# A change to a kernel

A Trainium2 kernel in raw Bass. Each change is traced through the code before it is run; then its result is given, and at the end why.

## The inputs

From the reference program:

~~~python
kernel_name = 'mk_prb_d2_jaxref_r4_b72f57'
~~~

The reference program's inputs, by name, type and shape:

~~~text
L0_attn_x: float32 [4, 512, 512]
L0_attn_Wq: float32 [512, 512]
L0_attn_bq: float32 [512]
L0_attn_Wk: float32 [512, 128]
L0_attn_bk: float32 [128]
L0_attn_Wv: float32 [512, 128]
L0_attn_bv: float32 [128]
L0_attn_Wo: float32 [128, 512]
L0_attn_bo: float32 [512]
L0_ffn_w_gate: float32 [512, 8]
L0_ffn_w1: float32 [8, 512, 1024]
L0_ffn_w3: float32 [8, 512, 1024]
L0_ffn_w2: float32 [8, 1024, 512]
L1_attn_w_qkv: float32 [512, 1536]
L1_attn_w_out: float32 [512, 512]
L1_ffn_w_fc: float32 [1280, 512]
L1_ffn_w_proj: float32 [512, 1280]
~~~

## The kernel

This version passes the check below. Parts that the changes do not touch are left out, as marked.

~~~python
from contextlib import ExitStack
import concourse.bass as bass
from concourse import mybir
F32 = mybir.dt.float32
F32R = mybir.dt.float32r
BF16 = mybir.dt.bfloat16
I32 = mybir.dt.int32
ACT = mybir.ActivationFunctionType
ALU = mybir.AluOpType
AX = mybir.AxisListType.X
P = 128
BATCH, SEQ, D = 4, 512, 512
TOKENS = BATCH * SEQ
KC = D // P
RT = SEQ // P
NT = TOKENS // P
HD = 32
HPG = P // HD
EXPERTS, TOPK, INNER = 8, 2, 1024
SOFTCAP = 30.0
HID = 1280
HM = HID // P
EPS = 1e-5
NEG = -1e30
SLOTS = 256
TILES = (TOPK * TOKENS + EXPERTS * (SLOTS - 1)) // SLOTS
FEWEST = -(-TOPK * TOKENS // SLOTS)
NSLOT = TILES * SLOTS
SC = NSLOT // P
CH = 4
CW = INNER // CH
CSUB = CW // P
UPW = KC * CW
CHW = 2 * UPW + CSUB * D
def chain(eng, sem, start):
    count = [0]
    def link(ins):
        count[0] += 1
        ins.then_inc(sem, 1)
        eng.wait_ge(sem, start + count[0])
    return link
def repeat(eng, n, body):
    body(0, True)
    with eng.Fori(1, n) as i:
        body(i, False)
def turns(eng, turn):
    turn(0, True, False)
    with eng.Fori(1, BATCH - 1) as i:
        turn(i, False, False)
    turn(BATCH - 1, False, True)
def one(ap, i, pattern):
    return ap[bass.ds(i, 1)].rearrange(pattern)
def build(nc, x, wq, bq, wk, bk, wv, bv, wo, bo, w_gate, w1, w3, w2, w_qkv, w_out, w_fc, w_proj, cos, sin, out):
    ctx = ExitStack()
    def dram(name, shape, dt=F32):
        return nc.dram_tensor(name, shape, dt).ap()
# ... lines 57 to 63 left out
    def sb(stack, name, shape, dt=F32, side="left"):
        return stack.enter_context(nc.sbuf_tensor(name, shape, dt, side=side))
    def ps(stack, name, shape, dt=F32):
        return stack.enter_context(nc.psum_tensor(name, shape, dt))
    def sem(name):
        return ctx.enter_context(nc.semaphore(name))
    stage_done = sem("stage_done")
    passed = sem("passed")
    def settle(eng):
        eng.sem_inc(passed, 1)
    def end(eng):
        eng.drain().then_inc(stage_done, 1)
    def begin(eng, k):
        if k:
            eng.wait_ge(stage_done, 5 * k)
# ... lines 79 to 121 left out
    SLABS = 8
    def ternary_signs(eng, low):
        link = chain(eng, sign_step, 0)
        width = HM * D // SLABS
        for m in range(2):
            raw_, sign = (t[:, m].rearrange("p a b -> p (a b)") for t in (tern_raw, tern_sign))
            for n in range(SLABS):
                c = slice(n * width, (n + 1) * width)
                link(eng.tensor_scalar(low[:], raw_[:, c], thr[:, m, 1:2], None, ALU.is_lt))
                link(eng.tensor_scalar(raw_[:, c], raw_[:, c], thr[:, m, 0:1], None, ALU.is_gt))
                link(eng.tensor_tensor(sign[:, c], raw_[:, c], low[:], ALU.subtract))
    def sign_block(k, c):
        m, n = divmod(k, HM)
        if m == 0:
            return tern_sign[:, 0, n, c * P:(c + 1) * P]
        flat = tern_sign[:, 1].rearrange("p a b -> p (a b)")
        return flat[:, c * HID + n * P:c * HID + (n + 1) * P]
    def sign_slice(k):
        m, n = divmod(k, HM)
        if m == 0:
            return fcT[:, :, n * P:(n + 1) * P]
        return projT[:, n, :].rearrange("p (c q) -> p c q", c=KC)
    LN_STEPS = 8
    def norm_buffers(stack, name):
        return dict(stats=sb(stack, name + "_stats", [P, RT, 6]), mv=sb(stack, name + "_mv", [P, RT, 2]),
                    var=sb(stack, name + "_var", [P, RT]), rstd=sb(stack, name + "_rstd", [P, RT]),
                    tmp=sb(stack, name + "_tmp", [P, RT]))
    def statistics(dve, src, ln, t):
        return dve.bn_stats(ln["stats"][:, t, :], src[:, t, :])
# ... lines 151 to 165 left out
    def normed(dve, src, dst, ln):
        for t in range(RT):
            last = dve.tensor_scalar(dst[:, t, :], src[:, t, :], ln["mv"][:, t, 0:1], ln["rstd"][:, t:t + 1],
                                     ALU.subtract, ALU.mult)
        return last
    def rows(ap):
        return ap.rearrange("(k p) n -> p k n", p=P)
    def weights0(W, strips, st):
        G = 4
# ... lines 175 to 184 left out
        def sp(eng):
            eng.dma_start(rq[:], rows(wq)).then_inc(w_in0, 16)
            eng.dma_start(rk[:], rows(wk)).then_inc(w_in0, 16)
            eng.dma_start(rv[:], rows(wv)).then_inc(w_in0, 16)
            eng.dma_start(rwo[:], wo).then_inc(w_in0, 16)
            row = "(o n) -> o n"
# ... lines 191 to 196 left out
        def pool(eng):
# ... lines 198 to 201 left out
            for r, s in ((rq[:].rearrange("p k n -> p (k n)"), qsum[:].rearrange("p k n -> p (k n)")),
                         (braw[:, 0:D], bsum[:])):
                heads = r.rearrange("p (h g d) -> p h g d", g=G, d=HD)
                total = s.rearrange("p (h d) -> p h d", d=HD)
                link(eng.tensor_tensor(total, heads[:, :, 0, :], heads[:, :, 1, :], ALU.add))
                for g in (2, 3):
                    link(eng.tensor_tensor(total, total, heads[:, :, g, :], ALU.add))
            def split_turned(src, name):
                a_hi, a_lo, b_hi, b_lo = (W[f"{name}{v}_{s}"] for v in "AB" for s in ("hi", "lo"))
                def halves(t):
                    flat = t[:].rearrange("p k n -> p (k n)") if len(t.shape) == 3 else t[:]
                    return flat.rearrange("p (h two i) -> p h two i", two=2, i=HD // 2)
                pairs = src.rearrange("p (h i two) -> p h two i", two=2, i=HD // 2)
# ... lines 215 to 220 left out
            def split(src, hi, lo):
                link(eng.tensor_copy(hi, src))
                link(eng.tensor_tensor(lo, src, hi.bitcast(F32), ALU.subtract))
# ... lines 224 to 234 left out
    def norm_stage(weights):
# ... lines 236 to 260 left out
        def x_of(b):
            return xin[:, bass.ds(b, 1)].rearrange("p a t d -> p (a t) d")
        def pool(eng):
            constants(eng)
            eng.iota(token[:], pattern=[[P, NT]], base=0, channel_multiplier=1,
                     allow_small_or_imprecise_dtypes=True)
            attend["pool"](eng)
# ... lines 268 to 273 left out
            def turn(b, first):
                eng.wait_ge(xn_ready, b + 1)
                eng.dma_start(one(xn_b, b, "a p t d -> (a p) t d"), xn[:]).then_inc(xn_stored, 16)
                eng.wait_ge(xtl_done, KC * b + KC)
                for s, t in enumerate((xth, xtl)):
                    eng.dma_start(one(xt0_d[s], b, "a p n -> (a p) n"),
                                  t[:].bitcast(F32).rearrange("p k n -> p (k n)")).then_inc(xt_stored, 16)
# ... lines 281 to 286 left out
        def act(eng):
            def root(b):
                eng.wait_ge(ln_step, LN_STEPS * b + 3)
                nc.scalar.activation(ln["rstd"][:], ln["var"][:], ACT.Sqrt).then_inc(sqrt_done, 1)
            def turn(b, first, last):
# ... lines 292 to 296 left out
                for k in range(KC):
                    eng.wait_ge(xt_done, KC * b + k + 1)
                    nc.scalar.copy(xth[:, k, :], xt_ps[:, k, :]).then_inc(xth_done, 1)
                eng.wait_ge(lgT_done, b + 1)
                if not first:
                    eng.wait_ge(lg_done, b)
                nc.scalar.copy(lgT[:], lgT_ps[0:EXPERTS, :]).then_inc(lgT_copied, 1)
                eng.wait_ge(lg_done, b + 1)
                nc.scalar.copy(logits[:].rearrange("p t e -> p (t e)")[:, bass.ds(b * (RT * EXPERTS), RT * EXPERTS)],
                               lg_ps[:]).then_inc(lg_copied, 1)
            root(0)
# ... lines 308 to 328 left out
            def stats(b):
                for t in range(RT):
                    last = statistics(eng, x_of(b), ln, t)
                layer_norm(eng, ln, ln_step, LN_STEPS * b, sqrt_done, b + 1, last)
# ... lines 333 to 344 left out
        def pe(eng):
            eng.wait_ge(const_done, 10)
            def turn(b, first, last):
# ... lines 348 to 354 left out
                if first:
                    eng.wait_ge(wg_split, 2)
                else:
                    eng.wait_ge(lgT_copied, b)
                for k in range(KC):
# ... lines 360 to 374 left out
    def route_stage():
# ... lines 376 to 405 left out
        def pool(eng):
            eng.iota(e_iota[:], pattern=[[0, NT], [1, EXPERTS]], base=0, channel_multiplier=0,
                     allow_small_or_imprecise_dtypes=True)
            eng.iota(e_below[:], pattern=[[0, NT], [1, EXPERTS]], base=-EXPERTS, channel_multiplier=0,
                     allow_small_or_imprecise_dtypes=True)
            eng.iota(steps[:], pattern=[[0, EXPERTS], [SLOTS, EXPERTS]], base=0, channel_multiplier=0,
                     allow_small_or_imprecise_dtypes=True)
            eng.iota(tile_i[:], pattern=[[1, TILES + 1], [0, EXPERTS]], base=0, channel_multiplier=0,
                     allow_small_or_imprecise_dtypes=True).then_inc(iota_done, 1)
        def act(eng):
            nc.scalar.activation(probs[:], logits[:], ACT.Tanh, scale=1.0 / SOFTCAP).then_inc(tanh_done, 1)
            eng.wait_ge(exp_ready, 1)
            nc.scalar.activation(probs[:], work[:], ACT.Exp, scale=SOFTCAP).then_inc(exp_done0, 1)
            for m in range(2):
                eng.wait_ge(tern_in[m], 16)
                for n in range(HM):
                    nc.scalar.activation(magnitude[:, n % 2], tern_raw[:, m, n], ACT.Abs,
                                         accum_out=sums[:, m, n:n + 1]).then_inc(abs_done, 1)
                    if HM * m + n:
                        eng.wait_ge(abs_done, HM * m + n)
        def pe(eng):
            eng.wait_ge(ahead_done, 1)
            flat = ahead[:].rearrange("p t e -> p (t e)")
            eng.matmul(rank_ps[:], before_b[:], chosen[:].rearrange("p t e -> p (t e)"), start=True, stop=False)
            eng.matmul(rank_ps[:], ones_b[:], flat[:, 0:NT * EXPERTS], start=False, stop=True)
            eng.matmul(count_ps[:], ones_b[:], flat[:, NT * EXPERTS:], start=True, stop=True).then_inc(rank_done, 1)
            eng.wait_ge(tot_done, 1)
            eng.matmul(tot_ps[:], ones[:], tot[:], start=True, stop=True).then_inc(sum_done, 1)
        def dve(eng):
            link = chain(eng, r_step, 0)
            def over_e(ap):
                return ap.unsqueeze(2).to_broadcast(shape)
# ... lines 438 to 489 left out
            eng.tensor_scalar(thr[:, :, 1], mean[:], -0.7, None, ALU.mult).then_inc(thr_done, 1)
        return dict(sp=lambda eng: early["xtl0"](eng), pool=pool, act=act, dve=dve, pe=pe)
    def expert_stage():
        st = ExitStack()
# ... lines 494 to 514 left out
        def last_of(eng):
            return eng.value_load(before_last[0:1, 0:1], min_val=FEWEST - 2, max_val=TILES - 2) + 1
        def between(eng, end_, turn):
            with eng.Fori(1, TILES) as i:
                with eng.If(i < end_):
                    turn(i)
# ... lines 521 to 524 left out
        def load(eng, e, c):
            r = c % 2
            for n, w in enumerate((w1_c, w3_c)):
                eng.dma_start(raw[:, r, n * UPW:(n + 1) * UPW].rearrange("p (k j) -> p k j", k=KC),
                              one(w, e, "a p k i -> (a p) k i")[:, :, c * CW:(c + 1) * CW]).then_inc(w_in[r], 16)
            eng.dma_start(raw[:, r, 2 * UPW:CHW].rearrange("p (s d) -> p s d", s=CSUB),
                          one(w2_c, e, "a c p s d -> (a c) p s d")[c]).then_inc(w_in[r], 16)
        def first_chunks(eng):
            e = eng.value_load(tile_expert[0:1, 0:1], min_val=0, max_val=EXPERTS - 1)
            for c in range(2):
                load(eng, e, c)
        early["experts"] = first_chunks
        def sp(eng):
            last = last_of(eng)
            def turn(i, first):
                e = eng.value_load(tile_expert[0:1, bass.ds(i, 1)], min_val=0, max_val=EXPERTS - 1)
                for c in range(CH):
                    if first and c < 2:
                        continue
                    eng.wait_ge(wlo_done, CH * i + c - 1)
                    load(eng, e, c)
            turn(0, True)
            between(eng, last + 1, lambda i: turn(i, False))
        def pool(eng):
            last = last_of(eng)
            def turn(i, first):
                if not first:
                    eng.wait_ge(xs_t, i)
                eng.tensor_copy(xidx[:], slot_token[:, bass.ds(2 * i, 2)]).then_inc(idx_done, 1)
                eng.wait_ge(idx_done, i + 1)
                settle(eng)
                for h in range(2):
                    eng.indirect_dma_start(out=xg[:, h, :], out_offset=None, in_=xn_d,
                                           in_offset=bass.IndirectOffsetOnAxis(ap=xidx[:, h:h + 1], axis=0)
                                           ).then_inc(x_in, 16)
                eng.wait_ge(x_in, 32 * i + 32)
            turn(0, True)
            between(eng, last + 1, lambda i: turn(i, False))
        def act(eng):
            def split(i, c):
                g, s, r = CH * i + c, c % CH, c % 2
                eng.wait_ge(w_in[r], 48 * (2 * i + c // 2 + 1))
                if not (isinstance(g, int) and g < CH):
                    eng.wait_ge(used, g - CH + 1)
                nc.scalar.copy(whi[:, s, :], raw[:, r, :]).then_inc(whi_done, 1)
            def xs_hi(i):
                eng.wait_ge(xs_t, i + 1)
                nc.scalar.copy(xth[:], x_ps[:]).then_inc(xsh_done, 1)
            def turn(i, first, last=False):
                for c in range(CH):
# ... lines 575 to 585 left out
            def y_rows(i, first):
                eng.wait_ge(used, CH * i + CH)
                nc.scalar.copy(ysb[:], y_ps[:]).then_inc(y_copied, 1)
                eng.wait_ge(y_copied, i + 1)
                eng.dma_start(one(y_t, i, "a p h d -> (a p) h d"), ysb[:]).then_inc(y_stored, 16)
# ... lines 591 to 594 left out
            def middle(i):
                turn(i, False)
                eng.wait_ge(y_stored, 16 * i)
                settle(eng)
# ... lines 599 to 605 left out
        def dve(eng):
            def split(i, c):
                g, s, r = CH * i + c, c % CH, c % 2
                eng.wait_ge(whi_done, g + 1)
                eng.tensor_tensor(wlo[:, s, :], raw[:, r, :], whi[:, s, :].bitcast(F32), ALU.subtract).then_inc(wlo_done, 1)
            def xs_lo(i):
                eng.wait_ge(xsh_done, i + 1)
                eng.tensor_tensor(xtl[:], x_ps[:], xth[:].bitcast(F32), ALU.subtract).then_inc(xsl_done, 1)
# ... lines 614 to 634 left out
            last = last_of(eng)
            between(eng, last, lambda i: turn(i, False))
            turn(last, False, last=True)
        def pe(eng):
            def rows_t(i, first):
                eng.wait_ge(x_in, 32 * i + 32)
                if not first:
                    eng.wait_ge(xsl_done, i)
                for k in range(KC):
                    for h in range(2):
                        last = eng.transpose(x_ps[:, k, h * P:(h + 1) * P], xg[:, h, k * P:(k + 1) * P], ident[:])
                last.then_inc(xs_t, 1)
# ... lines 647 to 693 left out
            last = last_of(eng)
            between(eng, last, lambda i: turn(i, False))
            turn(last, False, last=True)
        return dict(sp=sp, pool=pool, act=act, dve=dve, pe=pe)
    def mlp_stage(W):
# ... lines 699 to 701 left out
        WH = 2 * D
# ... lines 703 to 731 left out
        def x1_of(b):
            return x1[:, bass.ds(b, 1)].rearrange("p a t d -> p (a t) d")
        def w_half(t, b, h):
            return t[:, bass.ds(b, 1), h * WH:(h + 1) * WH].rearrange("p k n -> p (k n)")
        def sp(eng):
            def load_x(b):
                eng.dma_start(x1_of(b), one(r0_b, b, "a p t d -> (a p) t d")).then_inc(r0_in, 16)
            def load_w(b):
                eng.dma_start(raw[:, 0, :], one(qkv_k, b, "a p n -> (a p) n")[:, 0:WH]).then_inc(w_in1[0], 16)
                eng.dma_start(raw[:, 1, 0:D], one(qkv_k, b, "a p n -> (a p) n")[:, WH:]).then_inc(w_in1[1], 16)
                eng.dma_start(raw[:, 1, D:], one(out_k, b, "a p n -> (a p) n")).then_inc(w_in1[1], 16)
            def store_xt(b):
                eng.wait_ge(xtl_done, KC * b + KC)
                for s, t in enumerate((xth, xtl)):
                    eng.dma_start(one(xt1_d[s], b, "a p n -> (a p) n"),
                                  t[:].bitcast(F32).rearrange("p k n -> p (k n)")).then_inc(xt_stored, 16)
            def turn(b, first, last):
                if not last:
# ... lines 750 to 752 left out
                    store_xt(b + 1)
                else:
                    eng.wait_ge(xt_done, KC * BATCH)
                    eng.wait_ge(wlo_done, 2 * BATCH)
# ... lines 757 to 782 left out
            def gathered(b):
                for t in range(RT):
                    eng.wait_ge(yg_in[t], 16 * TOPK * (b + 1))
            def turn(b, first, last):
                if not last:
                    gather(b + 1)
                    gathered(b + 1)
                    settle(eng)
# ... lines 791 to 793 left out
        def act(eng):
            def root(b):
                eng.wait_ge(ln_step, LN_STEPS * b + 3)
                nc.scalar.activation(ln["rstd"][:], ln["var"][:], ACT.Sqrt).then_inc(sqrt_done, 1)
            def xt_hi(b, first=False):
                if not first:
                    eng.wait_ge(xt_stored, 32 * b)
                    eng.wait_ge(hid_done, HM * b)
                for k in range(KC):
                    eng.wait_ge(xt_done, KC * b + k + 1)
                    nc.scalar.copy(xth[:, k, :], xt_ps[k % 2][:]).then_inc(xth_done, 1)
            def turn(b, first, last):
                for m in range(HM):
# ... lines 807 to 814 left out
                    if m < 2:
                        h = m
                        eng.wait_ge(w_in1[h], 16 * (h + 1) * (b + 1))
                        nc.scalar.copy(w_half(W["hi"], b, h), raw[:, h, :]).then_inc(whi_done, 1)
                    if m == 6 and not last:
                        root(b + 1)
# ... lines 821 to 838 left out
            def moments(b, last):
                layer_norm(eng, ln, ln_step, LN_STEPS * b, sqrt_done, b + 1, last)
            def xt_lo(b, first=False):
                if not first:
                    eng.wait_ge(xt_stored, 32 * b)
                    eng.wait_ge(hid_done, HM * b)
                for k in range(KC):
                    eng.wait_ge(xth_done, KC * b + k + 1)
                    eng.tensor_tensor(xtl[:, k, :], xt_ps[k % 2][:], xth[:, k, :].bitcast(F32),
                                      ALU.subtract).then_inc(xtl_done, 1)
# ... lines 849 to 881 left out
        def pe(eng):
            def x_transposed(b, ks, first=False):
                eng.wait_ge(xn_ready, b + 1)
                for k in ks:
                    if not (first and k < 2):
                        eng.wait_ge(xtl_done, KC * b + k - 1)
                    for t in range(RT):
                        last = eng.transpose(xt_ps[k % 2][:, t * P:(t + 1) * P], xn[:, t, k * P:(k + 1) * P], ident[:])
                    last.then_inc(xt_done, 1)
            def turn(b, first, last):
                def hidden(m):
                    q, g = m % 2, HM * b + m
                    if not (first and m < 2):
                        eng.wait_ge(relu_done, g - 1)
                    for k in range(KC):
                        if m == 0:
                            eng.wait_ge(xtl_done, KC * b + k + 1)
                        for v in (xth, xtl):
                            end_ = eng.matmul(h_ps[q][:], fcT[:, k, m * P:(m + 1) * P], v[:, k, :],
                                              start=(k == 0 and v is xth), stop=(k == KC - 1 and v is xtl))
                    end_.then_inc(hid_done, 1)
                hidden(0)
                for m in range(HM):
# ... lines 905 to 907 left out
                    if not last and m >= HM - 2:
                        x_transposed(b + 1, (0, 1) if m == HM - 2 else (2, 3))
                    eng.wait_ge(hlo_done, HM * b + m + 1)
                    if m == 0 and not first:
# ... lines 912 to 920 left out
    WIDTH = [P * (i + 1) for i in range(RT)]
    ORDER = [3, 2, 0, 1]
    BANK_END = [0, 2, 2, 3]
    S_AT = [896, 1024, 512, 0]
    T_WIDTH = [SEQ - P * k for k in range(RT)]
    T_AT = [0, 512, 1024, 896]
    TRI = sum(WIDTH)
    def attention_stage(L, W, V_strip, groups, per_body, per_batch, rotated, xt_d, res_d, dst_d):
        NH = 4 * groups
        HB = 4 * per_body
        bodies = groups // per_body
        batches_per_body = per_body // per_batch if per_body >= per_batch else 1
        VW = P * per_batch
        XB = 1
        n_ = lambda t: f"{t}_{L}"
        st = ExitStack()
        if rotated:
            pth, ptl = (sb(st, n_(t), [P, 2, TRI], F32R) for t in ("pt_hi", "pt_lo"))
        xth = sb(st, n_("axt_hi"), [P, XB, KC, SEQ], F32R)
        xtl = sb(st, n_("axt_lo"), [P, XB, KC, SEQ], F32R)
        if V_strip is None:
            V_strip = strips(st, L)
        stacked = not rotated
        if stacked:
            plain = {w: sb(st, n_(w + "_hi_lo"), [P, 2, SEQ], F32R) for w in "qk"}
            stack = {w: sb(st, n_(w + "_stack"), [3 * HD, 2, HPG, SEQ], F32R) for w in "qk"}
            moved = {w: dram(n_(w + "_moved"), (P, 2, SEQ)) for w in "qk"}
            STACK = dict(q=(0, 0, 1), k=(0, 1, 0))
            moved_out = {w: sem(n_(w + "_moved_out")) for w in "qk"}
            stack_in = {w: sem(n_(w + "_stack_in")) for w in "qk"}
        else:
            qh, ql, kh, kl = (sb(st, n_(t), [P, 2, SEQ], F32R) for t in ("q_hi", "q_lo", "k_hi", "k_lo"))
        vf = sb(st, n_("v"), [P, RT, VW])
        vh, vl = V_strip
        probs = sb(st, n_("p"), [P, 2, TRI])
        if not rotated:
            pth, ptl = (sb(st, n_(t), [P, 2, TRI], F32R) for t in ("pt_hi", "pt_lo"))
        nmax = sb(st, n_("nmax"), [P, 2, RT])
        rsum = sb(st, n_("rsum"), [P, 2, RT, HPG])
        rinv = sb(st, n_("rinv"), [P, RT, HPG])
        oraw = sb(st, n_("o_raw"), [P, SEQ])
        on = sb(st, n_("o_rows"), [P, RT, P])
        oth = sb(st, n_("ot_hi"), [P, per_batch, SEQ], F32R)
        otl = sb(st, n_("ot_lo"), [P, per_batch, SEQ], F32R)
        res = sb(st, n_("res"), [P, 2, D])
        if rotated:
            ra, rb, rot = (sb(st, n_(t), [P, SEQ]) for t in ("ra", "rb", "rot"))
            low = sb(st, "tern_below", [P, HM * D // SLABS], BF16)
            zero = sb(st, "zero", [P, SLOTS])
            table = sb(st, "table", [SC, P])
            zero_done, table_zero, scattered, table_in, tail_zero = (
                sem(n) for n in ("zero_done", "table_zero", "scattered", "table_in", "tail_zero"))
        s_ps = ps(st, n_("s_ps"), [P, 3 * SEQ])
        t_ps = ps(st, n_("t_ps"), [P, 3 * SEQ])
        o_ps = ps(st, n_("o_ps"), [P, SEQ])
        pj = ps(st, n_("pj"), [P, SEQ])
        st.close()
        (s_done, max_done, exp_done, t_done, th_done, tl_done, pv_done, oraw_done, rinv_done, oh_done,
         vh_done, vl_done, pj_done, pj_free, qh_done, ql_done, ro_done) = (sem(n_(t)) for t in (
             "s_done", "max_done", "exp_done", "t_done", "th_done", "tl_done", "pv_done", "oraw_done", "rinv_done",
             "oh_done", "vh_done", "vl_done", "pj_done", "pj_free", "qh_done", "ql_done", "ro_done"))
        strips_zero = sem(n_("strips_zero"))
        xt_in = [sem(n_(f"axt_in{i}")) for i in range(XB)]
        res_in = [sem(n_(f"res_in{i}")) for i in range(2)]
        stored = [sem(n_(f"stored{i}")) for i in range(2)]
        SIGNS_AT = {5: 1, 7: 1, 8: 3, 9: 1, 11: 1, 12: 3, 13: 3, 14: 3, 15: 2, 16: 2}
        def jobs(s):
            out_ = []
            g, left = divmod(s - 6, HPG)
            ended = left == 0 and 0 <= g < groups
            if ended:
                out_ += [("rows", g, 0)]
            for back, parts in ((7, (0, 1)), (8, (2,)), (9, (3,))):
                g, left = divmod(s - back, 4)
                if left == 0 and 0 <= g < groups and (g + 1) % per_batch == 0:
                    out_ += [("out", g, t) for t in parts]
            g, j = s // 4 + 1, s % 4
            if 0 <= g < groups:
                fresh = g % per_batch == 0
                if rotated:
                    out_ += {0: [], 1: [("qA", g, 0), ("qB", g, 0)], 2: [("kA", g, 0), ("kB", g, 0)],
                             3: [("v", g, RT - 1)]}[j]
                else:
                    out_ += {0: [("q", g, 0)], 1: [("k", g, 0)], 2: [("v", g, 0), ("v", g, 1)] if fresh else [],
                             3: [("v", g, 2), ("v", g, 3)] if fresh else []}[j]
            if ended:
                out_ += [("back", (s - 6) // HPG, 0)]
            if rotated:
                before = sum(n for t, n in SIGNS_AT.items() if t < s)
                out_ += [("sign", before + n, 0) for n in range(SIGNS_AT.get(s, 0))]
                if s == NH:
                    out_ += [("table", 0, 0)]
            return out_
        number = {}
        for s in range(-4, NH + 6):
            for job in jobs(s):
                number[job] = len(number)
        uses = sum(len(jobs(s)) for s in range(HB, 2 * HB))
        class At:
            def __init__(self, i=None):
                self.i = i
            def __call__(self, value, per_body_):
                return value if self.i is None else value + per_body_ * (self.i - 1)
            def heads(self, v):
                return self(v, HB)
            def tiles(self, v):
                return self(v, RT * HB)
            def groups(self, v, times=1):
                return self(v, times * per_body)
            def jobs(self, v):
                return self(v, uses)
            def batches(self, v, times=1):
                return self(v, times * batches_per_body)
        def run(eng, step):
            for s in range(-4, HB):
                step(eng, s, At())
            if bodies > 2:
                with eng.Fori(1, bodies - 1) as i:
                    for s in range(HB, 2 * HB):
                        step(eng, s, At(i))
            for s in range(HB * (bodies - 1), NH + 6):
                step(eng, s, At())
        def last_out(g):
            before = ("out", g // per_batch * per_batch - 1, RT - 1)
            return number.get(before)
        def pe_jobs(eng, todo, at):
            for job in todo:
                what, g, t = job
                u = number[job]
                b = g // per_batch
                if u:
                    eng.wait_ge(pj_free, at.jobs(u))
                if what in ("q", "qA") and g % per_batch == 0:
                    eng.wait_ge(xt_in[b % XB], at.batches(32 * (b // XB + 1), 32 // XB))
                x_h, x_l = xth[:, b % XB], xtl[:, b % XB]
                if what == "sign":
                    m, n = divmod(g, HM)
                    eng.wait_ge(sign_step, 3 * SLABS * (m + 1))
                    for c in range(KC):
                        last = eng.transpose(pj[:].bitcast(BF16)[:, c * P:(c + 1) * P], sign_block(g, c), ident_b[:])
                    last.then_inc(pj_done, 1)
                    continue
                if what == "table":
                    eng.wait_ge(table_in, 16)
                    eng.transpose(pj[:, 0:SC], table[:], ident[0:SC, 0:SC]).then_inc(pj_done, 1)
                    continue
                if what in ("rows", "back"):
                    if what == "rows":
                        eng.wait_ge(oraw_done, at.groups(g + 1))
                    else:
                        eng.wait_ge(pj_free, at.jobs(number[("rows", g, 0)] + 1))
                    for i in range(RT):
                        src = oraw[:, i * P:(i + 1) * P] if what == "rows" else on[:, i, :]
                        last = eng.transpose(pj[:, i * P:(i + 1) * P], src, ident[:])
                    last.then_inc(pj_done, 1)
                    continue
                if what == "out":
                    eng.wait_ge(pj_free, at.jobs(number[("back", g, 0)] + 1))
                    c = slice(t * P, (t + 1) * P)
                    terms = [(a[:, k, c], w_[:, k, :]) for k in range(per_batch)
                             for a, w_ in ((oth, W["o_hi"]), (oth, W["o_lo"]), (otl, W["o_hi"]))]
                    if rotated:
                        terms += [(W["ones_r"][:, 0:P], W["bo_hi"][:]), (W["ones_r"][:, 0:P], W["bo_lo"][:])]
                    o = pj[:]
                elif what == "v" and rotated:
                    for i in range(RT):
                        c = slice(i * P, (i + 1) * P)
                        terms = [(a[:, k, c], w_[:, k, :]) for k in range(KC)
                                 for a, w_ in ((x_h, W["v_hi"]), (x_h, W["v_lo"]), (x_l, W["v_hi"]))]
                        terms += [(W["ones_r"][:, 0:P], W["bv_hi"][:]), (W["ones_r"][:, 0:P], W["bv_lo"][:])]
                        for n, (a, b_) in enumerate(terms):
                            last = eng.matmul(pj[:, c], a, b_, start=(n == 0), stop=(n == len(terms) - 1))
                    last.then_inc(pj_done, 1)
                    continue
                elif what == "v":
                    c = slice(t * P, (t + 1) * P)
                    terms = [(a[:, k, c], w_[:, k, :]) for k in range(KC)
                             for a, w_ in ((x_h, W["v_hi"]), (x_h, W["v_lo"]), (x_l, W["v_hi"]))]
                    o = pj[:]
                else:
                    w_hi, w_lo = W[what + "_hi"], W[what + "_lo"]
                    c = slice((g % per_batch) * P, (g % per_batch + 1) * P)
                    terms = [(w_[:, k, c], v[:, k, :]) for k in range(KC)
                             for w_, v in ((w_hi, x_h), (w_hi, x_l), (w_lo, x_h))]
                    if rotated:
                        terms += [(W["b" + what + "_hi"][:], W["ones_r"][:]), (W["b" + what + "_lo"][:], W["ones_r"][:])]
                    o = pj[:]
                for n, (a, b_) in enumerate(terms):
                    last = eng.matmul(o, a, b_, start=(n == 0), stop=(n == len(terms) - 1))
                last.then_inc(pj_done, 1)
        def pe_step(eng, s, at):
            if 0 <= s < NH:
                g, j = divmod(s, 4)
                if j == 0:
                    if rotated:
                        eng.wait_ge(ql_done, at.groups(2 * g + 2, 2))
                    else:
                        for w in "qk":
                            eng.wait_ge(stack_in[w], at.groups(48 * (g + 1), 48))
                if s:
                    eng.wait_ge(exp_done, at.tiles(RT * s))
                r = slice(HD * j, HD * (j + 1))
                for i in ORDER:
                    o = s_ps[:, S_AT[i]:S_AT[i] + WIDTH[i]]
                    if stacked:
                        pairs = [(stack["q"][:, g % 2, j], stack["k"][:, g % 2, j])]
                    else:
                        pairs = [(a[r, g % 2], b[r, g % 2]) for a, b in ((qh, kh), (qh, kl), (ql, kh))]
                    for n, (a, b) in enumerate(pairs):
                        eng.matmul(o, a[:, i * P:(i + 1) * P], b[:, 0:WIDTH[i]], start=(n == 0), stop=False)
                    eng.matmul(s_ps[:, S_AT[i] + i * P:S_AT[i] + (i + 1) * P], ident_b[:], mask_b[:],
                               start=False, stop=True).then_inc(s_done, 1)
            pe_jobs(eng, jobs(s)[:1], at)
            m = s - 1
            if 0 <= m < NH:
                eng.wait_ge(exp_done, at.tiles(RT * (m + 1)))
                if m:
                    eng.wait_ge(tl_done, at.heads(m))
                for k in range(RT):
                    for i in range(k, RT):
                        last = eng.transpose(t_ps[:, T_AT[k] + (i - k) * P:T_AT[k] + (i - k + 1) * P],
                                             probs[:, m % 2, S_AT[i] + k * P:S_AT[i] + (k + 1) * P], ident[:])
                last.then_inc(t_done, 1)
            pe_jobs(eng, jobs(s)[1:2], at)
            m = s - 2
            if 0 <= m < NH:
                g, j = divmod(m, 4)
                eng.wait_ge(tl_done, at.heads(m + 1))
                if j == 0 and g:
                    eng.wait_ge(oraw_done, at.groups(g))
                if j % 2 == 0:
                    eng.wait_ge(vl_done, at.groups(2 * g + j // 2 + 1, 2))
                for k in range(RT):
                    o = o_ps[:, k * P:SEQ]
                    c = slice(T_AT[k], T_AT[k] + T_WIDTH[k])
                    for n, (a, b) in enumerate(((vh, pth), (vh, ptl), (vl, pth))):
                        last = eng.matmul(o, a[:, k, j * P:(j + 1) * P], b[:, m % 2, c],
                                          start=(j == 0 and k == 0 and n == 0), stop=(j == 3 and k == 3 and n == 2))
                last.then_inc(pv_done, 1)
            pe_jobs(eng, jobs(s)[2:], at)
        def strip(t, half):
            return t[:, :, 320 * half:320 * (half + 1)].rearrange("p k (j c) -> p k j c", j=2)[:, :, :, 0:HD]
        def v_of(g, half):
            c = (g % per_batch) * P + 2 * HD * half
            return vf[:, :, c:c + 2 * HD].rearrange("p k (j d) -> p k j d", j=2)
        def strips_due(s):
            if s % 2 == 0 and 0 <= s < NH:
                return s // 4, s % 4 // 2
        def scale_of(what):
            return HD ** -0.5 if what[0] == "q" else 1.0
        def act_jobs(eng, todo, at):
            for job in todo:
                what, g, t = job
                if what == "sign":
                    eng.wait_ge(pj_done, at.jobs(number[job] + 1))
                    nc.scalar.copy(sign_slice(g), pj[:].bitcast(BF16)[:, 0:D].rearrange("p (c q) -> p c q", c=KC)
                                   ).then_inc(pj_free, 1)
                    continue
                if what == "back":
                    eng.wait_ge(pj_done, at.jobs(number[job] + 1))
                    if last_out(g) is not None:
                        eng.wait_ge(pj_done, at.jobs(last_out(g) + 1))
                    nc.scalar.copy(oth[:, g % per_batch, :], pj[:]).then_inc(oh_done, 1)
                    continue
                if what[0] not in "qk" or what.endswith("A"):
                    continue
                if stacked:
                    dst = plain[what][:, 0]
                    if g:
                        eng.wait_ge(moved_out[what], at.groups(16 * g, 16))
                else:
                    dst = (qh if what[0] == "q" else kh)[:, g % 2, :]
                if what.endswith("B"):
                    eng.wait_ge(ro_done, at.groups(2 * g + (what[0] == "k") + 1, 2))
                else:
                    eng.wait_ge(pj_done, at.jobs(number[job] + 1))
                if g >= 2 and not stacked:
                    eng.wait_ge(s_done, at.tiles(RT * 4 * (g - 1)))
                nc.scalar.activation(dst, rot[:] if rotated else pj[:], ACT.Copy,
                                     scale=scale_of(what)).then_inc(qh_done, 1)
        def act_step(eng, s, at):
            if 0 <= s < NH:
                q = s % 2
                g, j = divmod(s, HPG)
                if s >= 2:
                    eng.wait_ge(t_done, at.heads(s - 1))
                if g >= 2 and j == 0:
                    eng.wait_ge(rinv_done, at.groups(g - 1))
                for n, i in enumerate(ORDER):
                    eng.wait_ge(max_done, at.tiles(RT * s + BANK_END[n] + 1))
                    c = slice(S_AT[i], S_AT[i] + WIDTH[i])
                    nc.scalar.activation(probs[:, q, c], s_ps[:, c], ACT.Exp, bias=nmax[:, q, i:i + 1],
                                         accum_out=rsum[:, g % 2, i, j:j + 1]).then_inc(exp_done, 1)
            act_jobs(eng, jobs(s)[:1], at)
            m = s - 1
            if 0 <= m < NH:
                eng.wait_ge(t_done, at.heads(m + 1))
                if m >= 2:
                    eng.wait_ge(pv_done, at.heads(m - 1))
                nc.scalar.copy(pth[:, m % 2, :], t_ps[:, 0:TRI]).then_inc(th_done, 1)
            if s % HPG == 1 and 0 <= s - 5 < NH:
                g = (s - 5) // HPG
                eng.wait_ge(pv_done, at.heads(HPG * (g + 1)))
                if g:
                    eng.wait_ge(pj_done, at.jobs(number[("rows", g - 1, 0)] + 1))
                nc.scalar.copy(oraw[:], o_ps[:]).then_inc(oraw_done, 1)
            if strips_due(s):
                g, half = strips_due(s)
                if half == 0:
                    b = g // per_batch
                    eng.wait_ge(pj_free, at.jobs(number[("v", b * per_batch, RT - 1)] + 1))
                if g:
                    eng.wait_ge(pv_done, at.heads(4 * g - 2 + 2 * half))
                elif half == 0 and not rotated:
                    eng.wait_ge(strips_zero, 2)
                nc.scalar.copy(strip(vh, half), v_of(g, half)).then_inc(vh_done, 1)
            act_jobs(eng, jobs(s)[1:], at)
        def dve_jobs(eng, todo, at):
            for job in todo:
                what, g, t = job
                u = number[job]
                b = g // per_batch
                if what == "sign":
                    continue
                if what == "table":
                    eng.wait_ge(pj_done, at.jobs(u + 1))
                    eng.tensor_copy(slot_token[:], pj[:, 0:SC]).then_inc(pj_free, 1)
                elif what == "rows":
                    eng.wait_ge(exp_done, at.tiles(RT * HPG * (g + 1)))
                    if g:
                        eng.wait_ge(pj_free, at.jobs(number[("rows", g - 1, 0)] + 1))
                        eng.wait_ge(pj_done, at.jobs(number[("back", g - 1, 0)] + 1))
                    eng.reciprocal(rinv[:], rsum[:, g % 2]).then_inc(rinv_done, 1)
                    eng.wait_ge(rinv_done, at.groups(g + 1))
                    eng.wait_ge(pj_done, at.jobs(u + 1))
                    eng.tensor_tensor(on[:].rearrange("p i (j d) -> p i j d", d=HD),
                                      pj[:].rearrange("p (i j d) -> p i j d", d=HD, j=HPG),
                                      rinv[:].unsqueeze(3).to_broadcast([P, RT, HPG, HD]), ALU.mult).then_inc(pj_free, 1)
                elif what == "back":
                    eng.wait_ge(oh_done, at.groups(g + 1))
                    eng.tensor_tensor(otl[:, g % per_batch, :], pj[:], oth[:, g % per_batch, :].bitcast(F32),
                                      ALU.subtract).then_inc(pj_free, 1)
                elif what == "v":
                    if g and (t == 0 or rotated):
                        eng.wait_ge(vl_done, at.groups(2 * g, 2))
                    eng.wait_ge(pj_done, at.jobs(u + 1))
                    eng.tensor_copy(vf[:].rearrange("p t n -> p (t n)") if rotated else vf[:, t, :], pj[:]).then_inc(pj_free, 1)
                elif what == "out":
                    eng.wait_ge(pj_done, at.jobs(u + 1))
                    eng.wait_ge(res_in[t % 2], at.batches(16 * (2 * b + t // 2 + 1), 32))
                    eng.tensor_tensor(res[:, t % 2, :], pj[:], res[:, t % 2, :], ALU.add).then_inc(pj_free, 1)
                elif what.endswith("A"):
                    eng.wait_ge(pj_done, at.jobs(u + 1))
                    eng.tensor_tensor(ra[:], pj[:], W["cos"][:], ALU.mult).then_inc(pj_free, 1)
                else:
                    turn = 2 * g + (what[0] == "k") + 1
                    src = pj
                    if rotated:
                        eng.wait_ge(pj_done, at.jobs(u + 1))
                        eng.tensor_tensor(rb[:], pj[:], W["sin"][:], ALU.mult).then_inc(pj_free, 1)
                        eng.wait_ge(pj_free, at.jobs(u + 1))
                        eng.tensor_tensor(rot[:], ra[:], rb[:], ALU.add).then_inc(ro_done, 1)
                        src = rot
                        eng.wait_ge(ro_done, at.groups(turn, 2))
                    if stacked:
                        hi, lo = plain[what][:, 0], plain[what][:, 1]
                    else:
                        hi, lo = (t[:, g % 2, :] for t in ((qh, ql) if what[0] == "q" else (kh, kl)))
                    eng.wait_ge(qh_done, at.groups(turn, 2))
                    ins = eng.scalar_tensor_tensor(lo, src[:], scale_of(what), hi.bitcast(F32),
                                                   ALU.mult, ALU.subtract)
                    ins.then_inc(ql_done if rotated else pj_free, 1)
        def dve_step(eng, s, at):
            if 0 <= s < NH:
                q = s % 2
                for n, i in enumerate(ORDER):
                    eng.wait_ge(s_done, at.tiles(RT * s + BANK_END[n] + 1))
                    eng.tensor_reduce(nmax[:, q, i:i + 1], s_ps[:, S_AT[i]:S_AT[i] + WIDTH[i]], AX, ALU.max,
                                      negate=True).then_inc(max_done, 1)
            dve_jobs(eng, jobs(s)[:1], at)
            m = s - 1
            if 0 <= m < NH:
                eng.wait_ge(th_done, at.heads(m + 1))
                if m >= 2:
                    eng.wait_ge(pv_done, at.heads(m - 1))
                eng.tensor_tensor(ptl[:, m % 2, :], t_ps[:, 0:TRI], pth[:, m % 2, :].bitcast(F32),
                                  ALU.subtract).then_inc(tl_done, 1)
            if strips_due(s):
                g, half = strips_due(s)
                eng.wait_ge(vh_done, at.groups(2 * g + half + 1, 2))
                eng.tensor_tensor(strip(vl, half), v_of(g, half), strip(vh, half).bitcast(F32),
                                  ALU.subtract).then_inc(vl_done, 1)
            dve_jobs(eng, jobs(s)[1:], at)
        res_t = res_d.rearrange("(t p) d -> t p d", p=P)
        dst_t = dst_d.rearrange("(t p) d -> t p d", p=P)
        def load_xt(eng, b, at):
            for t, src in ((xth, xt_d[0]), (xtl, xt_d[1])):
                eng.dma_start(t[:, b % XB].bitcast(F32).rearrange("p k n -> p (k n)"),
                              one(src, at.batches(b), "a p n -> (a p) n")).then_inc(xt_in[b % XB], 16)
        early["xt" + L] = lambda eng: load_xt(eng, 0, At())
        def load_res(eng, b, t, at):
            eng.dma_start(res[:, t % 2, :], one(res_t, at.batches(RT * b + t, RT), "a p d -> (a p) d")
                          ).then_inc(res_in[t % 2], 16)
        batches = groups // per_batch
        def sp_step(eng, s, at):
            if rotated and s == NH:
                eng.wait_ge(pj_done, number[("v", groups - 1, RT - 1)] + 1)
                early["experts"](eng)
            for job in jobs(s):
                what, g, t = job
                b = g // per_batch
                if what == "out":
                    eng.wait_ge(pj_free, at.jobs(number[job] + 1))
                    eng.dma_start(one(dst_t, at.batches(RT * b + t, RT), "a p d -> (a p) d"),
                                  res[:, t % 2, :]).then_inc(stored[t % 2], 16)
                    nb, nt_ = (b, t + 2) if t < 2 else (b + 1, t - 2)
                    if nb < batches:
                        eng.wait_ge(stored[t % 2], at.batches(16 * (2 * b + t // 2 + 1), 32))
                        load_res(eng, nb, nt_, at)
                if stacked and what in ("q", "k"):
                    eng.wait_ge(pj_free, at.jobs(number[job] + 1))
                    settle(eng)
                    if g:
                        eng.wait_ge(stack_in[what], at.groups(48 * g, 48))
                        settle(eng)
                    eng.dma_start(moved[what], plain[what][:].bitcast(F32)).then_inc(moved_out[what], 16)
                    if g >= 2:
                        eng.wait_ge(s_done, at.tiles(RT * HPG * (g - 1)))
                        settle(eng)
                    eng.wait_ge(moved_out[what], at.groups(16 * (g + 1), 16))
                    settle(eng)
                    for n, s_ in enumerate(STACK[what]):
                        eng.dma_start(stack[what][n * HD:(n + 1) * HD, g % 2].bitcast(F32),
                                      moved[what][:, s_, :].rearrange("(j d) n -> d j n", d=HD)
                                      ).then_inc(stack_in[what], 16)
                end_of = ("v", g, RT - 1) if per_batch == 1 else ("k", (b + 1) * per_batch - 1, 0)
                if job == end_of and b + XB < batches:
                    eng.wait_ge(pj_done, at.jobs(number[job] + 1))
                    load_xt(eng, b + XB, at)
        def sp(eng):
            for t in range(2):
                load_res(eng, 0, t, At())
            if rotated:
                times = (TILES - FEWEST) * SLOTS * D // (P * SLOTS)
                eng.wait_ge(zero_done, 1)
                eng.dma_start(y_d[FEWEST * SLOTS:].rearrange("r (h c) -> (r h) c", c=SLOTS).rearrange("(p n) c -> p n c", p=P),
                              zero[:].unsqueeze(1).to_broadcast([P, times, SLOTS])).then_inc(tail_zero, 16)
            run(eng, sp_step)
            if rotated:
                eng.wait_ge(tail_zero, 16)
            for q in range(2):
                eng.wait_ge(stored[q], 16 * 2 * batches)
        def pool(eng):
            if not rotated:
                for t in V_strip:
                    eng.memset(t[:].bitcast(F32), 0.0).then_inc(strips_zero, 1)
                return
            eng.memset(zero[:], 0.0).then_inc(zero_done, 1)
            eng.wait_ge(zero_done, 1)
            eng.dma_start(slot_tok_d.rearrange("(c p) o -> c (p o)", p=P), zero[0:SC, 0:P]).then_inc(table_zero, 16)
            eng.wait_ge(table_zero, 16)
            for k in range(TOPK):
                for t in range(NT):
                    eng.indirect_dma_start(out=slot_tok_d, out_offset=bass.IndirectOffsetOnAxis(
                        ap=slot[:, k, t:t + 1], axis=0), in_=token[:, t:t + 1], in_offset=None).then_inc(scattered, 16)
            ternary_signs(eng, low)
            eng.wait_ge(scattered, 16 * TOPK * NT)
            eng.dma_start(table[:], slot_tok_d.rearrange("(c p) o -> c (p o)", p=P)).then_inc(table_in, 16)
            eng.wait_ge(table_in, 16)
        return dict(sp=sp, pool=pool, act=lambda e: run(e, act_step),
                    dve=lambda e: run(e, dve_step), pe=lambda e: run(e, pe_step))
    def strips(stack, L):
        return [sb(stack, f"v_strip_{s}_{L}", [P, RT, 640], F32R) for s in ("hi", "lo")]
    def with_zero_strips(stage, pair, done):
        def pool(eng):
            for t in pair:
                last = eng.memset(t[:].bitcast(F32), 0.0)
            last.then_inc(done, 1)
            eng.wait_ge(done, 1)
        return dict(stage, pool=pool)
    for s in ("hi", "lo"):
        W0[f"o_{s}"] = sb(layer0, f"w0_o_{s}", [P, 1, D], F32R)
        W0[f"bo_{s}"] = sb(layer0, f"b0_o_{s}", [1, D], F32R)
    W0["ones_r"] = sb(layer0, "ones_r", [1, SEQ], F32R)
    W0["cos"] = sb(layer0, "cos_sb", [P, SEQ])
    W0["sin"] = sb(layer0, "sin_sb", [P, SEQ])
    strip0 = strips(layer0, "l0")
    x_rows = x.rearrange("b t d -> (b t) d")
    out_rows = out.rearrange("b t d -> (b t) d")
    stages = [norm_stage(lambda stack: weights0(W0, strip0, stack)), route_stage(),
              attention_stage("l0", W0, strip0, BATCH, 2, 1, True, xt0_d, x_rows, r0_d)]
    layer0.close()
    stages.append(expert_stage())
    layer1 = ExitStack()
    W1 = {s: sb(layer1, f"w1_{s}", [P, KC, 4 * D], F32R) for s in ("hi", "lo")}
    for n, name in enumerate(("q", "k", "v", "o")):
        for s in ("hi", "lo"):
            W1[f"{name}_{s}"] = W1[s][:, :, n * D:(n + 1) * D]
    stages.append(mlp_stage(W1))
    ternary.close()
    stages.append(attention_stage("l1", W1, None, BATCH * 4, 4, 4, False, xt1_d, r1_d, out_rows))
    layer1.close()
    block = ctx.enter_context(nc.Block())
    def program(eng, name):
        for k, stage in enumerate(stages):
            begin(eng, k)
            stage[name](eng)
            if k + 1 < len(stages):
                end(eng)
    @block.sync
    def _(sp):
        program(sp, "sp")
    @block.gpsimd
    def _(pool):
        program(pool, "pool")
    @block.scalar
    def _(act):
        program(act, "act")
    @block.vector
    def _(dve):
        program(dve, "dve")
    @block.tensor
    def _(pe):
        program(pe, "pe")
    ctx.close()
NAMES = ["L0_attn_x", "L0_attn_Wq", "L0_attn_bq", "L0_attn_Wk", "L0_attn_bk", "L0_attn_Wv", "L0_attn_bv", "L0_attn_Wo",
         "L0_attn_bo", "L0_ffn_w_gate", "L0_ffn_w1", "L0_ffn_w3", "L0_ffn_w2", "L1_attn_w_qkv", "L1_attn_w_out",
         "L1_ffn_w_fc", "L1_ffn_w_proj"]
def kernel(**inputs):
# ... lines 1450 to 1454 left out
    angle = (np.arange(SEQ, dtype=np.float32)[None, :] * np.tile(inv_freq, P // (HD // 2))[:, None]).astype(np.float32)
    nc = bacc.Bacc("TRN2", target_bir_lowering=False, num_devices=1)
    arrays, args = {}, []
    for name in NAMES:
        a = np.ascontiguousarray(inputs[name])
        arrays[f"in_{name}"] = a
        args.append(nc.dram_tensor(f"in_{name}", a.shape, mybir.dt.from_np(a.dtype), kind="ExternalInput").ap())
    for name, a in (("cos", np.cos(angle)), ("sin", np.sin(angle))):
        arrays[f"in_{name}"] = a
        args.append(nc.dram_tensor(f"in_{name}", a.shape, F32, kind="ExternalInput").ap())
    args.append(nc.dram_tensor("out_0", (BATCH, SEQ, D), F32, kind="ExternalOutput").ap())
# ... lines 1466 to 1469 left out
~~~

## The check

Each version is built for the chip and then run in the instruction-level simulator with its race detector on. The run must end, and the outputs must be finite and agree with the reference within bounds. A version can fail by a data race, a semaphore race, a deadlock, NaN or inf, wrong values, a read of memory that it has not written, or a refusal by the build. The simulator fills memory that was never written with NaN and refuses most reads of bytes that still belong to an earlier tile.

## Change 1, to the kernel above

~~~diff
--- before.py
+++ after.py
@@ -1130,7 +1130,10 @@
                         eng.matmul(o, a[:, i * P:(i + 1) * P], b[:, 0:WIDTH[i]], start=(n == 0), stop=False)
                     eng.matmul(s_ps[:, S_AT[i] + i * P:S_AT[i] + (i + 1) * P], ident_b[:], mask_b[:],
                                start=False, stop=True).then_inc(s_done, 1)
-            pe_jobs(eng, jobs(s)[:1], at)
+            todo = jobs(s)
+            slots = {0: (), 1: (1,), 2: (1, 3), 3: (0, 1, 3)}.get(len(todo), (0, 1, 2) + (3,) * len(todo))
+            put = lambda place: pe_jobs(eng, [job for job, slot_ in zip(todo, slots) if slot_ == place], at)
+            put(0)
             m = s - 1
             if 0 <= m < NH:
                 eng.wait_ge(exp_done, at.tiles(RT * (m + 1)))
@@ -1141,7 +1144,7 @@
                         last = eng.transpose(t_ps[:, T_AT[k] + (i - k) * P:T_AT[k] + (i - k + 1) * P],
                                              probs[:, m % 2, S_AT[i] + k * P:S_AT[i] + (k + 1) * P], ident[:])
                 last.then_inc(t_done, 1)
-            pe_jobs(eng, jobs(s)[1:2], at)
+            put(1)
             m = s - 2
             if 0 <= m < NH:
                 g, j = divmod(m, 4)
@@ -1156,8 +1159,12 @@
                     for n, (a, b) in enumerate(((vh, pth), (vh, ptl), (vl, pth))):
                         last = eng.matmul(o, a[:, k, j * P:(j + 1) * P], b[:, m % 2, c],
                                           start=(j == 0 and k == 0 and n == 0), stop=(j == 3 and k == 3 and n == 2))
+                    if k == 0:
+                        put(2)
                 last.then_inc(pv_done, 1)
-            pe_jobs(eng, jobs(s)[2:], at)
+            else:
+                put(2)
+            put(3)
         def strip(t, half):
             return t[:, :, 320 * half:320 * (half + 1)].rearrange("p k (j c) -> p k j c", j=2)[:, :, :, 0:HD]
         def v_of(g, half):
~~~

### Trace

1. The diff, hunk by hunk (all in `pe_step`).
   - Hunk 1: `pe_jobs(eng, jobs(s)[:1], at)` becomes `put(0)`. A table maps job index to place: one job → 1; two → 1, 3; three → 0, 1, 3; four or more → 0, 1, 2, 3, 3… Touches PSUM `pj` and semaphores `pj_done`, `pj_free`.
   - Hunk 2: the place after the transposes into `t_ps` becomes `put(1)`.
   - Hunk 3: `put(2)` runs inside the `o_ps` loop after `k == 0`, before `pv_done`; an `else` runs it where there is no such loop. `put(3)` comes after. ACT, DVE and SP steps are unchanged.

2. Names and order. `slots` is nondecreasing and never shorter than `todo`: length 4 gives seven entries, length 5 eight. `zip` therefore drops nothing, and each job is issued once in `number` order. `last` inside `pe_jobs` is local, so `last.then_inc(pv_done, 1)` still belongs to the final `o_ps` matmul. The `else` pairs with `if 0 <= m < NH`. Emission order closes.

3. Does a job in the middle of the `o_ps` group disturb that accumulation? `o_ps` and `pj` are separate [128, 512] fp32 tensors, each 2 KiB per partition, one bank's worth. A start flag clears bits over its own bank only, by the Trainium skill's PSUM page. The group's only start is at j=0, k=0, n=0. A `pj` matmul between k=0 and k=1 changes no bit of `o_ps`, given the separate banks. Closed.

4. Does a later place for short lists lose an order? Take layer 0, s=1: `qA`, `qB`. Now `qA` comes after the transposes for m=0 and `qB` at place 3. The transposes wait `exp_done` ≥ 4, satisfied by ACT step 0, and need no `tl_done` because m=0. DVE step 1 takes `qA` before `tl`, so it waits for `pj_done`; PE reaches `qA` without needing DVE's `tl` of this step. At s=2 the transposes for m=1 need `tl_done` ≥ 1, from DVE step 1, and the PV for head 0 needs the same value. `kB` then follows. Each `pj` overwrite still has `eng.wait_ge(pj_free, at.jobs(u))`, and readers still wait `pj_done`. No cycle and no unguarded access here.

5. Job lists for layer 0 (groups 4, per_batch 1, NH 16, HB 8, bodies 2; the middle `Fori` is absent and all `At()` values are literal).
   - s=5: qA2, qB2, sign. Three jobs, same places as before.
   - s=6: rows0, kA2, kB2, back0.
   - s=7: out0/0, out0/1, v2, sign.
   - s=8: out0/2, sign, sign, sign.
   - s=9: out0/3, qA3, qB3, sign.
   - s=10: rows1, kA3, kB3, back1.
   - s=11: out1/0, out1/1, v3, sign.
   - s=12: out1/2, sign ×3.
   - s=13: `divmod(13 - 9, 4)` = (1, 0), giving out1/3; g = 13 // 4 + 1 = 4 gives no projection; `SIGNS_AT[13]` is 3. So out1/3, sign, sign, sign.
   - s=14 has five; s=15 and s=16 four; s=17 to 21 one or two.

6. The question for place 2: who must free job 1 before job 2 can start, and does that engine first need this step's `pv_done`? `pe_jobs` executes `eng.wait_ge(pj_free, at.jobs(u))`, so job 2 needs job 1 freed.
   On ACT, `act_jobs(eng, jobs(s)[1:], at)` comes after three things: the `pth` copy, the `oraw` copy, the strip copy. The `pth` copy waits `pv_done` ≥ m-1 = s-2, reached at PE step s-1. The strip copy waits `pv_done` ≥ 4g-2+2·half = s-2 likewise.
   The `oraw` copy is different. It runs when `s % HPG == 1 and 0 <= s - 5 < NH` and waits `pv_done` ≥ 4(g+1). With s = 4g+5, that is s-1, the count that PE step s itself produces. The suspect steps are s=5, 9, 13, 17.

7. Test the harmless steps first.
   - s=5: three jobs, nothing at place 2. Closed.
   - s=6: kB2 at place 2 needs kA2 freed. DVE does that with `ra`, after `tl`, whose `th_done` comes from the ACT copy before any job at [1:]. The strip subtraction needs `vh_done`, which has no same-step `pv_done`. It progresses.
   - s=7: v2 needs out0/1 freed by DVE; it progresses.
   - s=8: the second sign needs the first freed by ACT; no `oraw` copy at s=8, so it progresses.
   - s=9: qB3 needs qA3 freed. DVE frees it, needing `th_done` = 9, which ACT gives before its `oraw` wait. It progresses although ACT stands at `pv_done` ≥ 8.

8. s=13, traced fully.
   - PE: scores for head 13; out1/3 at place 0; transposes for m=12; first sign at place 1, incrementing `pj_done`. PV is for m=11 (g=2, j=3). After k=0, `put(2)` takes the second sign and waits for `pj_free` to reach `number[job]`, which includes the first sign's free. `pv_done` stands at 11.
   - The only consumer of a sign is ACT: `nc.scalar.copy(sign_slice(g), ...).then_inc(pj_free, 1)`. DVE has `if what == "sign": continue`.
   - ACT at s=13: `act_jobs(jobs(s)[:1])` skips `out`. It copies `pth` for m=12. Then 13 % 4 = 1 and 13-5 = 8, so g=2 and it executes `eng.wait_ge(pv_done, at.heads(12))`.
   - `pv_done` becomes 12 only from `last.then_inc(pv_done, 1)` after k=3 of the PV loop in which PE is stopped. The first sign's ACT copy is issued after the `oraw` copy.
   PE waits for ACT and ACT waits for PE. No other engine increments `pv_done`, and DVE frees only non-sign jobs here, so the count cannot be filled. In the earlier form the second sign sat after PV, which broke the loop.

9. Remaining places, briefly. s=17 has one job, at place 1 and freed by DVE, so it adds no second cycle. In layer 1 any such step lies behind the stop. The omitted `ternary_signs` callers do not matter: the cycle consists wholly of printed PE and ACT lines.

10. Weighing. Accesses to `pj`, `o_ps` and `t_ps` keep their guards, so no race, stale read or wrong value was found ahead of s=13. The cycle at layer 0, s=13 does not depend on timing: PE's second sign and ACT's `oraw` copy each wait for the other on every schedule. The forecast is a deadlock.

Verdict before the run: it deadlocks (chance of passing: 2 in 100).

### Result

The version deadlocked.

~~~text
DeadlockException: Deadlock detected!
simulate(): machine quiescent with 9 timeline(s) still parked — deadlock:
  Core 0: PE waits for ACT, ACT waits for PE.
  The program has branches, so an instruction said to be still to come may never run.
  Core 0: PE is stuck at I-6914 (EventSemaphore, just before kernel.py:1060): pj_free_l0 (Sem159) is 42 and must be >= 43. ACT I-1713 (TensorCopy, kernel.py:1183) would add 1, but comes 2 instructions after I-1710, where ACT is stuck; 22 more instructions would add to it.
  Core 0: ACT is stuck at I-1710 (EventSemaphore, just before kernel.py:1233): pv_done_l0 (Sem152) is 11 and must be >= 12. PE I-6927 (Matmult, kernel.py:1160) would add 1, but comes 13 instructions after I-6914, where PE is stuck; 4 more instructions would add to it.
  Core 0: DVE is stuck at I-3838 (TensorReduce, kernel.py:1305): s_done_l0 (Sem146) is 56 and must be >= 57. PE I-6938 (Matmult, kernel.py:1131) would add 1, but comes 22 instructions after I-6914, where PE is stuck; 7 more instructions would add to it.
  Core 0: PL is stuck at I-1174 (TensorLoad, kernel.py:516): stage_done (Sem100) is 11 and must be >= 15. ACT I-1770 (Drain, just before kernel.py:569) would add 1, but comes 35 instructions after I-1710, where ACT is stuck; 13 more instructions would add to it.
  Core 0: SP is stuck at I-150 (DMACopy, kernel.py:1341
~~~

## Trying a fix

Step 8 holds: PE at `put(2)` needs `pj_free_l0` 43, at 42; ACT's `oraw` copy needs `pv_done_l0` 12, at 11. A repair can let ACT free sign one first. Moving `oraw` behind `act_jobs` does so and keeps every PE place. The printed message is cut at SP.

~~~diff
--- before.py
+++ after.py
@@ -1226,10 +1226,4 @@
                     eng.wait_ge(pv_done, at.heads(m - 1))
                 nc.scalar.copy(pth[:, m % 2, :], t_ps[:, 0:TRI]).then_inc(th_done, 1)
-            if s % HPG == 1 and 0 <= s - 5 < NH:
-                g = (s - 5) // HPG
-                eng.wait_ge(pv_done, at.heads(HPG * (g + 1)))
-                if g:
-                    eng.wait_ge(pj_done, at.jobs(number[("rows", g - 1, 0)] + 1))
-                nc.scalar.copy(oraw[:], o_ps[:]).then_inc(oraw_done, 1)
             if strips_due(s):
                 g, half = strips_due(s)
@@ -1243,4 +1237,10 @@
                 nc.scalar.copy(strip(vh, half), v_of(g, half)).then_inc(vh_done, 1)
             act_jobs(eng, jobs(s)[1:], at)
+            if s % HPG == 1 and 0 <= s - 5 < NH:
+                g = (s - 5) // HPG
+                eng.wait_ge(pv_done, at.heads(HPG * (g + 1)))
+                if g:
+                    eng.wait_ge(pj_done, at.jobs(number[("rows", g - 1, 0)] + 1))
+                nc.scalar.copy(oraw[:], o_ps[:]).then_inc(oraw_done, 1)
         def dve_jobs(eng, todo, at):
             for job in todo:
~~~

At s=13 ACT copies the first sign without needing `pv_done` 12, so PE finishes PV and ACT then copies `o_ps`. `oraw_done` is first needed at s=14, by rows and the next group's PV, so no job of the same step waits for it. Strip copies fall on even steps and keep their order. Counts and guards are unchanged. The remaining risk is a cycle in layer 1, where place 2 holds only a V projection freed by DVE. Chance of passing: 92 in 100.

The patched version passed the check.

The passing run confirms that the cycle at s=13 is gone and that both layers run to the end with outputs in bounds; the patched version was not run on a chip. The patch cures the fault and keeps every place of the change on PE. It changes one order on ACT: the `oraw` copy now follows its later jobs at s = 4g+5, at s=13 all three sign copies. The printed code shows no other place to mend.

## Why change 1 failed

The rule comes from the code: each engine runs its stream in order, so two engines deadlock when each stands at a wait whose increment comes after the other's wait. Before the change the same ACT order was safe, because `jobs(s)[2:]` came after the `o_ps` loop and its increment. A chip would be expected to hang, since the Trainium skill's hang page lists unsatisfiable semaphore waits as a cause of hangs; not run there.

The trace in hindsight. The forecast was right. Step 8 decided it, on the reason that step 6 prepared. Step 7's separation also holds: at s=9 the place-2 job waits for DVE, at s=8 for ACT with no `oraw` copy due, and the run did get past both. Step 9 speaks of omitted `ternary_signs` callers, although the call `ternary_signs(eng, low)` is printed in the attention stage's `pool`; its conclusion stands, since the reported cycle does not involve that call. Its view that s=17 adds no second cycle agrees with the patched version, which passed.

To carry over. When a job that waits for another engine is moved ahead of a semaphore increment on its own engine, check whether the freeing engine, ahead of the freeing instruction, waits for that increment, directly or through a third engine, and do so for each kind of job and each step, since here only s=13 closed the cycle.
